# A change to a kernel

A Trainium2 kernel in raw Bass. Each change is traced through the code before it is run; then its result is given, and at the end why.

## The inputs

From the reference program:

~~~python
kernel_name = 'mk_conv_attn_hybrid_d2_conv_nchw384_bd3b13'
~~~

The reference program's inputs, by name, type and shape:

~~~text
x: float32 [8, 384, 32, 32]
L0_conv_norm_w: float32 [384]
L0_conv_in_proj_w: float32 [768, 384]
L0_conv_conv1d_w: float32 [384, 4]
L0_conv_conv1d_b: float32 [384]
L0_conv_x_proj_w: float32 [56, 384]
L0_conv_dt_proj_w: float32 [384, 24]
L0_conv_dt_proj_b: float32 [384]
L0_conv_A_log: float32 [384, 16]
L0_conv_D_param: float32 [384]
L0_conv_out_proj_w: float32 [384, 384]
L0_conv_scale_mod: float32 [1]
L0_conv_dw_w: float32 [384, 3, 3]
L0_conv_dw_b: float32 [384]
L0_conv_res_scale: float32 [1]
L1_attn_Wq: float32 [384, 384]
L1_attn_bq: float32 [384]
L1_attn_Wk: float32 [384, 384]
L1_attn_bk: float32 [384]
L1_attn_Wv: float32 [384, 384]
L1_attn_bv: float32 [384]
L1_attn_Wo: float32 [384, 384]
L1_attn_bo: float32 [384]
L1_ffn_c_fc_1: float32 [1536, 32]
L1_ffn_c_fc_2: float32 [1, 12]
L1_ffn_c_proj_1: float32 [32, 1536]
L1_ffn_c_proj_2: float32 [12, 1]
~~~

## The kernel

This version passes the check below. Parts that the changes do not touch are left out, as marked.

~~~python
from contextlib import ExitStack
import concourse.bass as bass
from concourse import mybir
F32 = mybir.dt.float32
BF16 = mybir.dt.bfloat16
ALU = mybir.AluOpType
ACT = mybir.ActivationFunctionType
AX = mybir.AxisListType.X
NB, C, HH, WW = 8, 384, 32, 32
L = HH * WW
KT = C // 128
HALF = L // 2
NS = 16
NTAP = 4
RANK = 24
NH, DH = 6, 64
QT = L // 128
FF = 1536
NF = FF // 128
KI = 32
WP = WW + 2
UP = L + 2 * (NTAP - 1)
ROWS = 2 * NS * KT
DROWS = NS * KT
VK = KT - 1
NG2 = 2 * NS
NHB = 5
YIN = 16 * 2 * NS
LAG = 2
(V_NW, V_CB, V_DTB, V_D, V_DWB, V_BQ, V_BK, V_BV, V_BO) = range(9)
V_CW, V_DW, V_A = 9, 13, 22
NV = V_A + NS
GROUPS = []
# ... lines 34 to 40 left out
NG = len(GROUPS)
# ... lines 42 to 59 left out
    out, at = [[] for _ in range(ROWS)], 0.0
    for kind, n, w in ITEMS:
# ... lines 62 to 64 left out
SLOTS = slots()
NEXT = ("next_square", "next_mean", "next_norm")
CROWDED = [n for n in range(1, NG + 1) if any({("values", n - 1), ("scores", n)} <= set(row) for row in SLOTS)]
# ... lines 68 to 71 left out
def hybrid_block(nc, x, chan, scal, k128, k32, w_in, w_x, w_dt, w_out, wq, wk, wv, wo, fc1, fc2, pr1, pr2, kept, bc_rows, out):
    with ExitStack() as ctx:
        def sb(name, shape, dt=F32):
            return ctx.enter_context(nc.sbuf_tensor(name, shape, dt))
        def sem(name):
            return ctx.enter_context(nc.semaphore(name))
        vec = sb("vec", [128, KT, NV])
# ... lines 79 to 83 left out
        rs_col, g_col, eps6, eps5, bq_s = tiny[:, 0:1], tiny[:, 1:2], tiny[:, 2:3], tiny[:, 3:4], tiny[:, 4:7]
        xp_w = sb("xp_w", [128, KT, 56])
        w_qp, w_ko, v_w = (sb(n, [128, KT, C]) for n in ("w_qp", "w_ko", "v_w"))
        q_w, op_w = w_qp, w_qp
# ... lines 88 to 95 left out
        stat = sb("stat", [128, 3, 4])
# ... lines 97 to 102 left out
        hb = [sb(f"hb{i}", [128, L]) for i in range(NHB)]
# ... lines 104 to 106 left out
        dtr = [narrow[32:32 + RANK, :], narrow[96:96 + RANK, :]]
        rr = narrow[64:64 + KI, :]
        fc_raw, fc_part = (t[:, 0:2, :].rearrange("p k t -> p (k t)")[:, 0:FF] for t in (zs, y))
        early = du_f[:, 0, 0:256]
        xa = sb("xa", [128, KT, L])
# ... lines 112 to 115 left out
        prob = sb("prob", [128, L])
# ... lines 117 to 125 left out
        gate = du_f
        soft = [[hb[0], hb[1], hb[2]], [tiled(area1)[:, k, :] for k in range(KT)]]
        uc = [uc_f, uc_b]
# ... lines 129 to 131 left out
        lnx_of = [xn1, xn2]
# ... lines 133 to 135 left out
        ctxk = xn_area[:, :].rearrange("p (j c) -> p j c", j=QT)
        hid = area0[:, 0:2 * FGRP * HALF].rearrange("p (s f t) -> p s f t", s=2, f=FGRP)
        pBC = [ctx.enter_context(nc.psum_tensor(f"pBC{i}", [128, L], F32)) for i in range(2)]
        pW = ctx.enter_context(nc.psum_tensor("pW", [128, 4, HALF], F32))
        bc_raw = [pt[64 * d:64 * d + 32, :] for d in range(2)]
# ... lines 141 to 147 left out
        pad_zero, sq_ready, ms_ready, ms_log, rstd_ready, xn_ready, ip_ready, ip_evac = (
            sem(n) for n in ("pad_zero", "sq_ready", "ms_ready", "ms_log", "rstd_ready", "xn_ready", "ip_ready",
                             "ip_evac"))
        dw_step, dwt_ready, dwp_step, sig_ready, loc_ready, xres_ready, cv_step, uc_ready = (
            sem(n) for n in ("dw_step", "dwt_ready", "dwp_step", "sig_ready", "loc_ready", "xres_ready",
                             "cv_step", "uc_ready"))
        xd_ready, xd_evac, yd_ready = (sem(n) for n in ("xd_ready", "xd_evac", "yd_ready"))
        dt_ready, relu_done, sp_abs, sp_exp, sp_ready, delta_ready, du_ready = (
            sem(n) for n in ("dt_ready", "relu_done", "sp_abs", "sp_exp", "sp_ready", "delta_ready", "du_ready"))
        da_ready, m1_done, scan_done, m2_done = (
            sem(n) for n in ("da_ready", "m1_done", "scan_done", "m2_done"))
        y_in = [sem(f"y_in{k}") for k in range(KT)]
        bc_out = [sem(f"bc_out{d}") for d in range(2)]
        b_in = [sem(f"b_in{i}") for i in range(2)]
        c_in = [sem(f"c_in{i}") for i in range(2)]
# ... lines 163 to 170 stand in the diff
        ct_ready, ct_evac, wo_ready, wo_add = (sem(n) for n in ("ct_ready", "ct_evac", "wo_ready", "wo_add"))
        xr_ready, xr_step, fc_ready, h_ready, r_done, r_evac, fo_ready, x2_ready = (
            sem(n) for n in ("xr_ready", "xr_step", "fc_ready", "h_ready", "r_done", "r_evac", "fo_ready",
                             "x2_ready"))
        LOG_EXP = "natural_log_exp_and_others"
        def at(per, b, n):
            v = b * per + n
            return max(v, 0) if isinstance(v, int) else v
        def alone(b):
            return isinstance(b, int) and b == NB
        def scores_bank(b, n):
# ... lines 182 to 187 stand in the diff
            iteration(0, True, False, True)
            with eng.Fori(1, NB - 1) as b:
                iteration(b, True, True, True)
            iteration(NB - 1, True, True, False)
            iteration(NB, False, True, False)
        def rows():
            return [(r, r // DROWS, r % DROWS // KT, r % KT) for r in range(ROWS)]
# ... lines 195 to 298 left out
        def _(pe):
            pe.wait_ge(consts_in, NCONST)
            rep = prob[0:12, C:2 * C]
            for k in range(KT):
                pe.matmul(pW[:, 0, k:k + 1], rep[:, 128 * k:128 * k + 128], small[0:12, 2:3], start=True, stop=True)
            pe.matmul(pW[0:KI, 1, 0:C], small[0:12, 3:4].broadcast_to([12, KI]), rep, start=True, stop=True)
            pe.wait_ge(prep_pool, 1)
            pe.matmul(pW[:, 2, 0:2], small[0:1, 32:33].broadcast_to([1, 128]), small[0:1, 0:2],
                      start=True, stop=True).then_inc(prep_pe, 1)
            pe.wait_ge(prep_dve, 1)
            def project(bank, w, cols, src, toks, done):
                for k in range(KT):
                    mm = pe.matmul(bank, w[:, k, cols], src[:, k, toks], start=(k == 0), stop=(k == KT - 1))
                mm.then_inc(done, 1)
            def in_project(b, part):
                if part == 0:
# ... lines 315 to 328 stand in the diff
                                       start=(k == 0), stop=(k == KT - 1))
                    mm.then_inc(ip_ready, 1)
            def average(bank, src, toks, done):
                for k in range(KT):
                    mm = pe.matmul(bank, ones_c, src[:, k, toks], start=(k == 0), stop=(k == KT - 1))
                mm.then_inc(done, 1)
# ... lines 335 to 342 stand in the diff
                for c in range(2):
                    mm = pe.matmul(dt_bank[g][:, c * HALF:(c + 1) * HALF], dt_w[d][:, 128 * k:128 * k + 128],
                                   dtr[d][:, c * HALF:(c + 1) * HALF], start=True, stop=True)
                mm.then_inc(dt_ready, 1)
            def scores(b, n):
                a, bank = b - 1, scores_bank(b, n)
                pe.wait_ge(pj_evac, at(NPJ, a, NPJ))
                if alone(b):
                    pe.wait_ge(m2_done, at(ROWS, a, ROWS))
                    if n >= 2:
                        pe.wait_ge(p_ready, at(NG, a, n - 1))
                elif n:
                    pe.wait_ge(p_ready, at(NG, a, n))
                for h, i, c0 in GROUPS[n]:
# ... lines 357 to 364 left out
                    mm = pe.matmul(bank[:, end - 128:end], ident_bf[:, :], causal_bf[:, :], start=False, stop=True)
                mm.then_inc(s_ready, 1)
            def transpose_prob(b, g):
                a = b - 1
                pe.wait_ge(p_ready, at(NG, a, g + 1))
                for half in range(2):
# ... lines 371 to 374 left out
                    for j in range(4):
                        mm = pe.transpose(prob_bank(b, half)[:, 128 * j:128 * j + 128],
                                          prob[:, half * HALF + 128 * j:half * HALF + 128 * j + 128], ident)
                    mm.then_inc(tr_ready, 1)
            def item(kind, n, b):
# ... lines 380 to 382 left out
                elif kind == "ln_mean":
                    for c in range(2):
                        if n == 0:
                            pe.wait_ge(xa_ready, at(6, a, 6))
                            pe.wait_ge(relu_done, at(6, latest(b), 6))
                            pe.wait_ge(sp_abs, at(6, latest(b), 6))
                        else:
                            pe.wait_ge(wo_add, at(6, a, 6))
                        average(pW[:, 2 * c, :], xa, slice(c * HALF, (c + 1) * HALF), ln_mean)
                elif kind == "ln_var":
                    for c in range(2):
                        pe.wait_ge(ln_sq, at(4, a, 2 * n + c + 1))
                        average(pW[:, 2 * c + 1, :], sq_of[n],
                                slice(c * HALF, (c + 1) * HALF), ln_var)
                elif kind == "proj":
                    if n == 0:
                        pe.wait_ge(q_in, at(16, a, 16))
                    elif n == 6:
# ... lines 401 to 408 stand in the diff
                    if n < 12:
                        m, c = n % 6 // 2, n % 2
                        project(bank, (q_w, k_w)[n // 6], slice(128 * m, 128 * m + 128), xn1,
                                slice(c * HALF, (c + 1) * HALF), pj_ready)
                    else:
                        j = n - 12
                        for k in range(KT):
                            mm = pe.matmul(bank[:, 0:C], xn1[:, k, 128 * j:128 * j + 128], v_w[:, k, :],
                                           start=(k == 0), stop=(k == KT - 1))
                        mm.then_inc(pj_ready, 1)
                elif kind == "scores" and alone(b):
# ... lines 420 to 429 left out
                elif kind == "values":
                    if n:
# ... lines 432 to 435 left out
                        for t, (h, i, c0) in enumerate(GROUPS[g]):
                            for j in range(i + 1):
                                mm = pe.matmul(pW[:, 3, DH * t:DH * t + DH], pt[:, c0 + 128 * j:c0 + 128 * j + 128],
                                               vtok[:, j, DH * h:DH * h + DH], start=(j == 0), stop=(j == i))
                        mm.then_inc(pv_done, 1)
                elif kind == "ctx_t":
                    m, c = n // 2, n % 2
                    pe.wait_ge(ctx_ready, at(NG, a, NG))
                    if n >= 4:
                        pe.wait_ge(ct_evac, at(6, a, n - 3))
                    for j in range(4):
                        mm = pe.transpose(pW[:, n % 4, 128 * j:128 * j + 128],
                                          ctxk[:, 4 * c + j, 128 * m:128 * m + 128], ident)
                    mm.then_inc(ct_ready, 1)
                elif kind == "wo":
# ... lines 451 to 453 left out
                    pe.wait_ge(ct_evac, at(6, a, 6))
                    if n >= 4:
                        pe.wait_ge(wo_add, at(6, a, n - 3))
# ... lines 457 to 464 stand in the diff
                                           xn2[:, k, c * HALF:(c + 1) * HALF], start=(k == 0), stop=(k == KT - 1))
                        mm.then_inc(xr_ready, 1)
                elif kind == "mlp":
                    c, q = n // (NFG + 1), n % (NFG + 1)
                    g = c * NFG + q
                    toks = slice(c * HALF, (c + 1) * HALF)
                    def hidden():
# ... lines 472 to 476 left out
                        for f in range(FGRP):
# ... lines 478 to 480 left out
                            mm = pe.matmul(pW[:, f, :], fc_bf[0:2 * KI, 128 * ft:128 * ft + 128],
# ... lines 482 to 485 left out
                    if q >= 1:
# ... lines 487 to 489 left out
                        for f in range(FGRP):
                            ft = FGRP * (q - 1) + f
                            mm = pe.matmul(pW[0:KI, 3, :], pr_w[:, ft, :], hid[:, (g - 1) % 2, f, :],
                                           start=(ft == 0), stop=(ft == NF - 1))
                        mm.then_inc(r_done, 1)
                elif kind == "mlp_out":
                    pe.wait_ge(r_evac, at(2, a, n + 1))
                    for m in range(KT):
                        mm = pe.matmul(pW[:, m, :], kout_w[:, 128 * m:128 * m + 128],
                                       rr[:, n * HALF:(n + 1) * HALF], start=True, stop=True)
                    mm.then_inc(fo_ready, 1)
                elif kind == "next_mean":
                    pe.wait_ge(x2_ready, at(2, b, 0))
                    pe.wait_ge(xd_evac, at(4, b + 1, 0))
                    pe.wait_ge(sq_ready, at(3, b + 1, 3))
                    for c in range(2):
                        average(pW[:, c, :], xsq, slice(c * HALF, (c + 1) * HALF), ms_ready)
            def iteration(b, layer0, layer1, more):
                if layer0:
# ... lines 509 to 526 stand in the diff
                    if more:
                        if not layer1:
                            item("next_mean", 0, b)
                        in_project(b + 1, 0)
                    for t in range(6):
                        m, c = t // 2, t % 2
                        if t == 0:
                            pe.wait_ge(yz_ready, at(3, b, 3))
                            pe.wait_ge(op_in, at(16, b, 16))
# ... lines 536 to 544 stand in the diff
                        item(kind, i, b)
            samples(pe, iteration)
        @block.scalar
        def _(act):
            act.wait_ge(consts_in, NCONST)
            act.wait_ge(prep_pool, 3)
            act.activation(vec[:, :, V_A:V_A + NS], vec[:, :, V_A:V_A + NS], ACT.Exp).then_inc(prep_act, 1)
            act.copy(ident_bf[:, :], ident)
            act.copy(causal_bf[:, :], early[:, 0:128]).then_inc(prep_act, 1)
# ... lines 554 to 564 stand in the diff
                act.wait_ge(dt_ready, at(6, b, 3 * d + k + 1))
                act.activation(soft[d][k][:, :], dt_bank[KT * d + k][:, :], ACT.Abs,
                               bias=vec[:, k, V_DTB:V_DTB + 1]).then_inc(sp_abs, 1)
            def soft_exp(b, d, k):
                act.wait_ge(sp_abs, at(6, b, 3 * d + k + 1))
                act.activation(soft[d][k][:, :], soft[d][k][:, :], ACT.Exp, scale=-1.0).then_inc(sp_exp, 1)
            def soft_log(b, d, k):
                act.wait_ge(sp_exp, at(6, b, 3 * d + k + 1))
                act.activation(soft[d][k][:, :], soft[d][k][:, :], ACT.Ln, bias=1.0).then_inc(sp_ready, 1)
            def decay(b, r):
                d, k = r // DROWS, r % KT
                n = r % DROWS // KT
                act.wait_ge(m2_done, at(ROWS, b, r - 1))
                if r % DROWS < KT:
                    act.wait_ge(delta_ready, at(6, b, 3 * d + k + 1))
                act.activation(pBC[r % 2][:, :], delta[d][:, k, :], ACT.Exp,
                               scale=vec[:, k, V_A + n:V_A + n + 1]).then_inc(da_ready, 1)
            def tap(b, j):
                if j == 0:
                    act.wait_ge(xn_ready, at(3, b, 3))
                    act.wait_ge(m1_done, at(ROWS, b, 0))
                    for k in range(KT):
                        act.wait_ge(y_in[k], at(YIN, b, 0))
# ... lines 588 to 597 stand in the diff
                    act.wait_ge(ip_ready, at(12, b, t + 1))
                    act.wait_ge(pad_zero, at(6, b, 6))
                    act.copy(up[:, m, NTAP - 1 + c * HALF:NTAP - 1 + (c + 1) * HALF], pW[:, t % 4, :])\
# ... lines 601 to 606 stand in the diff
                act.wait_ge(pj_evac, at(NPJ, a, NPJ))
                if h >= 2:
                    act.wait_ge(s_ready, at(NG, a, LAST[h - 2] + 1))
                act.copy(q_pad[h % 2][p0:p0 + DH, :], qT[p0:p0 + DH, h // 2, :]).then_inc(qp_ready, 1)
            def item(kind, n, b, early):
                a = b - 1
                if kind == "step_bc" and early:
                    narrow_copies(b, 1)
                elif kind == "step_in" and not early:
                    soft_abs(b, 1, n)
                    soft_exp(b, 1, n)
                    act.wait_ge(kept_out, at(16, b, 16))
                    act.activation(delta[1][:, n, :], dt_bank[KT + n][:, :], ACT.Relu,
                                   bias=vec[:, n, V_DTB:V_DTB + 1]).then_inc(relu_done, 1)
                elif kind == "step_log" and not early:
                    for k in range(KT):
                        soft_log(b, 1, k)
                elif kind == "ln_var" and early:
                    for c in range(2):
                        if n == 0:
                            act.wait_ge(du_ready, at(6, latest(b), 3))
                        act.wait_ge(ln_xc, at(4, a, 2 * n + c + 1))
                        toks = slice(c * HALF, (c + 1) * HALF)
                        act.activation(sq_of[n][:, :, toks], lnx_of[n][:, :, toks], ACT.Square).then_inc(ln_sq, 1)
                elif kind == "ln_scale" and early:
                    if n == 0:
                        act.wait_ge(bc_out[0], at(16, latest(b), 16))
# ... lines 634 to 645 stand in the diff
                    bank = pW[:, n % 4, :]
                    if n < 12:
                        m, c = n % 6 // 2, n % 2
                        toks = slice(c * HALF, (c + 1) * HALF)
                        if n >= 6:
                            act.wait_ge(delta_ready, at(6, latest(b), 6))
                        if n < 6:
                            ev = act.activation(qT[:, m, toks], bank, ACT.Identity, bias=bq_s[:, m:m + 1], scale=0.125)
                        else:
                            ev = act.activation(kT[:, m, toks], bank, ACT.Identity, bias=vec[:, m, V_BK:V_BK + 1])
                    else:
                        ev = act.copy(vtok[:, n - 12, :], bank[:, 0:C])
                    ev.then_inc(pj_evac, 1)
                elif kind == "scores" and early:
# ... lines 660 to 665 stand in the diff
                        for half in range(2):
                            act.wait_ge(tr_ready, at(2 * NG, a, 2 * g + half + 1))
                            if g:
                                act.wait_ge(pv_done, at(NG, a, g))
                            act.copy(pt[:, half * HALF:(half + 1) * HALF], prob_bank(b, half)).then_inc(pt_ready, 1)
                    if n < NG:
# ... lines 672 to 680 stand in the diff
                            st = 2 * (n % 2) + t
                            end = c0 + 128 * (i + 1)
# ... lines 683 to 688 stand in the diff
                    act.activation(ctxT[:, m, c * HALF:(c + 1) * HALF], pW[:, n % 4, :], ACT.Identity,
                                   bias=vec[:, m, V_BV:V_BV + 1]).then_inc(ct_evac, 1)
                elif kind == "mlp_in" and not early:
                    act.wait_ge(xr_ready, at(2, a, 2))
                    act.wait_ge(pv_done, at(NG, a, NG))
                    act.copy(xr_a, pS).then_inc(xr_step, 1)
                elif kind == "mlp" and not early:
                    c, q = n // (NFG + 1), n % (NFG + 1)
                    g = c * NFG + q
                    if q < NFG:
# ... lines 699 to 701 left out
                        act.activation(hid[:, g % 2, :, :], pW[:, 0:FGRP, :], ACT.Gelu).then_inc(h_ready, 1)
# ... lines 703 to 707 left out
                elif kind == "next_square" and early:
                    act.wait_ge(xn_in, at(16, b + 1, 16))
                    act.wait_ge(xr_ready, at(2, b, 0))
                    act.wait_ge(cv_step, at(24, b + 1, 0))
                    for k in range(KT):
                        act.activation(xsq[:, k, :], xnext[:, k, :], ACT.Square).then_inc(sq_ready, 1)
                elif kind == "next_mean" and not early:
                    act.wait_ge(ms_ready, at(2, b + 1, 2))
                    act.wait_ge(tr_ready, at(2 * NG, b, 0))
                    act.activation(rstd[:, :], pS, ACT.Ln, bias=eps6).then_inc(ms_log, 1)
                    act.wait_ge(ms_log, at(1, b + 1, 1))
                    act.activation(rstd[:, :], rstd[:, :], ACT.Exp, scale=-0.5).then_inc(rstd_ready, 1)
            def iteration(b, layer0, layer1, more):
                if layer0:
                    if isinstance(b, int) and b == 0:
                        act.preload_act_table_set(LOG_EXP)
# ... lines 724 to 755 stand in the diff
                            item(kind, i, b, True)
                        if r + 1 < ROWS:
                            decay(b, r + 1)
# ... lines 759 to 771 left out
        def _(dve):
# ... lines 773 to 799 left out
            def relu(b, k):
                dve.wait_ge(sp_abs, at(6, b, k + 1))
                dve.wait_ge(da_ready, at(ROWS, b, 0))
                dve.tensor_scalar(delta[0][:, k, :], dt_bank[k][:, :], vec[:, k, V_DTB:V_DTB + 1], 0.0,
                                  ALU.add, ALU.max).then_inc(relu_done, 1)
            def soft_sum(b, d, k):
                dve.wait_ge(relu_done, at(6, b, 3 * d + k + 1))
                dve.wait_ge(sp_ready, at(6, b, 3 * d + k + 1))
                dve.tensor_tensor(delta[d][:, k, :], delta[d][:, k, :], soft[d][k][:, :], ALU.add)\
                   .then_inc(delta_ready, 1)
            def times_u(b, d, k):
                dve.wait_ge(delta_ready, at(6, b, 3 * d + k + 1))
                if d == 0:
                    dve.wait_ge(m1_done, at(ROWS, b, 0))
                    dve.wait_ge(xres_ready, at(3, b, 3))
                else:
                    dve.wait_ge(yd_ready, at(6, b, 6))
                dve.tensor_tensor(du[d][:, k, :], delta[d][:, k, :], uc[d][:, k, :], ALU.mult).then_inc(du_ready, 1)
            def depthwise(b, lo, hi):
                for step in range(lo, hi):
                    j, k = step // VK, step % VK
                    win = xnp[:, k, j // 3:j // 3 + HH, j % 3:j % 3 + WW]
                    acc = gate[:, k, :].rearrange("p (h w) -> p h w", w=WW)
                    w = vec[:, k, V_DW + j:V_DW + j + 1]
                    if j == 0:
                        dve.wait_ge(xn_ready, at(3, b, k + 1))
                        dve.tensor_scalar(acc, win, w, vec[:, k, V_DWB:V_DWB + 1], ALU.mult, ALU.add)\
                           .then_inc(dw_step, 1)
                    else:
                        dve.wait_ge(dw_step, at(9 * VK, b, step - VK + 1))
                        dve.scalar_tensor_tensor(out=acc, in0=win, scalar=w, in1=acc, op0=ALU.mult,
                                                 op1=ALU.add).then_inc(dw_step, 1)
            def finish(b, t):
                m, c = t // 2, t % 2
                toks = slice(c * HALF, (c + 1) * HALF)
# ... lines 835 to 841 stand in the diff
                    d, j, k = step // 12, step % 12 // KT, step % KT
                    off = j if d == 0 else 2 * (NTAP - 1) - j
                    src, w = up[:, k, off:off + L], vec[:, k, V_CW + j:V_CW + j + 1]
                    if j == 0:
                        dve.wait_ge(ip_evac, at(12, b, 2 * k + 2))
                        dve.wait_ge(xn_ready, at(3, b, 3))
                        dve.wait_ge(m1_done, at(ROWS, b, 0))
                        dve.tensor_scalar(uc[d][:, k, :], src, w, None, ALU.mult).then_inc(cv_step, 1)
                    else:
                        dve.wait_ge(cv_step, at(24, b, step - 2))
                        dve.scalar_tensor_tensor(out=uc[d][:, k, :], in0=src, scalar=w, in1=uc[d][:, k, :],
                                                 op0=ALU.mult, op1=ALU.add).then_inc(cv_step, 1)
            def skip(b, d):
                for k in range(KT):
                    dve.wait_ge(uc_ready, at(6, b, 3 * d + k + 1))
                    dcol = vec[:, k, V_D:V_D + 1]
                    if d == 0:
                        dve.wait_ge(op_ready, at(6, b, 0))
                        dve.tensor_scalar(y[:, k, :], uc[0][:, k, :], dcol, None, ALU.mult).then_inc(yd_ready, 1)
                    else:
                        dve.wait_ge(yd_ready, at(6, b, k + 1))
                        dve.scalar_tensor_tensor(out=y[:, k, :], in0=uc[1][:, k, :], scalar=dcol,
                                                 in1=y[:, k, :], op0=ALU.mult, op1=ALU.add).then_inc(yd_ready, 1)
# ... lines 865 to 870 left out
            def output_row(b, r, n, k, d):
# ... lines 872 to 875 left out
                dve.tensor_tensor(hb[r % NHB][:, :], pBC[r % 2][:, :], c_row[g % 2][:, :], ALU.mult)\
                   .then_inc(m2_done, 1)
            def item(kind, n, b, early):
                a = b - 1
                if kind == "step_sum" and not early:
                    soft_sum(b, 1, n)
                    times_u(b, 1, n)
                elif kind == "ln_mean" and not early:
                    for c in range(2):
                        toks = slice(c * HALF, (c + 1) * HALF)
                        if n == 0:
                            dve.wait_ge(ip_ready, at(12, latest(b), 12))
                        dve.wait_ge(ln_mean, at(4, a, 2 * n + c + 1))
                        dve.tensor_tensor(lnx_of[n][:, :, toks], xa[:, :, toks],
# ... lines 890 to 900 stand in the diff
                        dve.wait_ge(p_ready, at(NG, a, n - 1))
                    for t, (h, i, c0) in enumerate(GROUPS[n]):
                        st = 2 * (n % 2) + t
                        mx = dve.tensor_reduce(stat[:, 0, st:st + 1], scores_bank(b, n)[:, c0:c0 + 128 * (i + 1)], AX, ALU.max,
                                               negate=True)
                    mx.then_inc(nmax_ready, 1)
                elif (kind == "scores" and early == (n not in CROWDED) and n >= 2
                      or kind == "values" and not early and n == NG):
# ... lines 909 to 921 stand in the diff
                    dve.wait_ge(wo_ready, at(6, a, n + 1))
                    dve.scalar_tensor_tensor(out=xa[:, m, toks], in0=pW[:, n % 4, :], scalar=vec[:, m, V_BO:V_BO + 1],
                                             in1=xa[:, m, toks], op0=ALU.add, op1=ALU.add).then_inc(wo_add, 1)
                elif kind == "mlp_in" and not early:
# ... lines 926 to 933 left out
                elif kind == "mlp_out" and not early:
                    toks = slice(n * HALF, (n + 1) * HALF)
# ... lines 936 to 938 left out
                elif kind == "next_norm" and early:
# ... lines 940 to 946 left out
                    for k in range(KT):
                        dve.scalar_tensor_tensor(out=xnp[:, k, 1:1 + HH, 1:1 + WW],
                                                 in0=xnext[:, k, :].rearrange("p (h w) -> p h w", w=WW),
                                                 scalar=vec[:, k, V_NW:V_NW + 1],
                                                 in1=rstd[:, :].rearrange("p (h w) -> p h w", w=WW),
                                                 op0=ALU.mult, op1=ALU.mult).then_inc(xn_ready, 1)
            def iteration(b, layer0, layer1, more):
# ... lines 954 to 982 stand in the diff
                        scan_row(b, r, n, k, d)
                        output_row(b, r, n, k, d)
                        for kind, i in beside(r, layer1, more):
# ... lines 986 to 997 left out
        def _(pool):
            pool.memset(small[0:1, 32:33], 1.0).then_inc(prep_pool, 1)
            pool.memset(narrow[:, :], 0.0).then_inc(prep_pool, 1)
            pool.memset(stat[:, :, :], 0.0).then_inc(prep_pool, 1)
            def item(kind, n, b):
                a = b - 1
                if (kind, n) == ("proj", 14):
                    pool.wait_ge(pj_ready, at(NPJ, a, 12))
                    pool.memset(q_pad[0], 0.0).then_inc(pad_e, 1)
# ... lines 1007 to 1018 stand in the diff
                    pool.wait_ge(b_in[g % 2], at(16 * NS, b, 16 * (g // 2 + 1)))
                if n == 0:
# ... lines 1021 to 1023 left out
                pool.tensor_tensor(hb[r % NHB][:, :], du[d][:, k, :], b_row[g % 2][:, :], ALU.mult)\
                    .then_inc(m1_done, 1)
            def sum_row(b, r):
                k = r % KT
                pool.wait_ge(m2_done, at(ROWS, b, r + 1))
# ... lines 1029 to 1032 left out
                pool.dma_start(y[:, k, :], hb[r % NHB][:, :], accum_op=ALU.add).then_inc(y_in[k], 16)
            def iteration(b, layer0, layer1, more):
                if layer0:
# ... lines 1036 to 1042 stand in the diff
                        pool.wait_ge(x_in, at(16, b, 16))
                        pool.tensor_tensor(xres[:, k, :], xres[:, k, :], gate[:, k, :], ALU.add).then_inc(xres_ready, 1)
                    for r, d, n, k in rows():
# ... lines 1046 to 1050 left out
                    for r in range(ROWS - LAG, ROWS):
                        sum_row(b, r)
                    for k in range(KT):
                        pool.wait_ge(y_in[k], at(YIN, b, YIN))
                        pool.wait_ge(ip_evac, at(12, b, 12))
# ... lines 1056 to 1080 left out
    at = {n[8:]: np.asarray(v) for n, v in inputs.items() if n.startswith("L1_attn_")}
# ... lines 1082 to 1112 left out
~~~

## The check

Each version is built for the chip and then run in the instruction-level simulator with its race detector on. The run must end, and the outputs must be finite and agree with the reference within bounds. A version can fail by a data race, a semaphore race, a deadlock, NaN or inf, wrong values, a read of memory that it has not written, or a refusal by the build. The simulator fills memory that was never written with NaN and refuses most reads of bytes that still belong to an earlier tile. The race detector takes semaphore waits and drains, with what follows from them, as order. Queue order serves between TensorE's matmuls and transposes, except in the row-tile case below; on another engine it does not order a compute instruction's write after an earlier compute instruction's read, whatever the distance. It also counts as data races, when nothing orders them, two engines on one PSUM bank and 32-partition quadrant, reads included; two matmuls from different row tiles of one tiling mode into one bank and quadrant; and two Pool instructions in which different Q7 cores both read or both write the same 16 partitions, the cores being counted from each operand's start partition. A wait on an engine's compute instruction covers its earlier compute instructions. Most reads of SBUF or PSUM bytes last written under another tensor's name are refused, padding included.

## Change 1, to the kernel above

~~~diff
--- before.py
+++ after.py
@@ -163,8 +163,8 @@
         q_in, k_in, v_in, op_in, o_in = (sem(n) for n in ("q_in", "k_in", "v_in", "op_in", "o_in"))
         pad_e, pad_o, qp_ready = (sem(n) for n in ("pad_e", "pad_o", "qp_ready"))
         yz_ready, op_ready, xa_ready = (sem(n) for n in ("yz_ready", "op_ready", "xa_ready"))
-        ln_mean, ln_xc, ln_sq, ln_var, ln_log, ln_rs, ln_xn, ln_xp = (
-            sem(n) for n in ("ln_mean", "ln_xc", "ln_sq", "ln_var", "ln_log", "ln_rs", "ln_xn", "ln_xp"))
+        ln_mean, ln_xc, ln_sq, ln_var, ln_log, ln_rs, ln_xn = (
+            sem(n) for n in ("ln_mean", "ln_xc", "ln_sq", "ln_var", "ln_log", "ln_rs", "ln_xn"))
         pj_ready, pj_evac, s_ready, nmax_ready, p_ready, tr_ready, pt_ready, pv_done, rinv_ready, ctx_ready = (
             sem(n) for n in ("pj_ready", "pj_evac", "s_ready", "nmax_ready", "p_ready", "tr_ready", "pt_ready",
                              "pv_done", "rinv_ready", "ctx_ready"))
@@ -182,6 +182,8 @@
             return pBC[0] if alone(b) and n % 2 else pS
         def prob_bank(b, half):
             return pBC[1][:, half * HALF:(half + 1) * HALF] if alone(b) else pW[:, 2 + half, :]
+        def out_bank(t):
+            return pBC[t // 2][:, t % 2 * HALF:(t % 2 + 1) * HALF] if t < 4 else pW[:, t - 4, :]
         def latest(b):
             return min(b, NB - 1) if isinstance(b, int) else b
         def samples(eng, iteration):
@@ -315,14 +317,15 @@
                     pe.wait_ge(xn_ready, at(3, b, 3))
                     pe.wait_ge(rstd_ready, at(1, b, 1))
                     pe.wait_ge(win_in, 16 if isinstance(b, int) else at(16, b, 0))
-                else:
-                    pe.wait_ge(xa_ready, at(6, b, 0))
                 for t in range(6 * part, 6 * part + 6):
                     m, c = t // 2, t % 2
                     if t % 6 >= 4:
                         pe.wait_ge(ip_evac, at(12, b, t - 3))
+                    elif t >= 8:
+                        pe.wait_ge(relu_done, at(6, b, 3))
+                        pe.wait_ge(sp_abs, at(6, b, 3))
                     elif t >= 6:
-                        pe.wait_ge(ip_evac, at(12, b, 6))
+                        pe.wait_ge(xd_evac, at(4, b, 2))
                     for k in range(KT):
                         mm = pe.matmul(pW[:, t % 4, :], ip_w[:, k, 128 * m:128 * m + 128],
                                        xnp[:, k, 1 + 16 * c:17 + 16 * c, 1:1 + WW],
@@ -335,8 +338,8 @@
             def step_size(b, d, k):
                 g = KT * d + k
                 pe.wait_ge(xd_evac, at(4, b, (1, 1, 2, 4, 4, 4)[g]))
-                if g < 2:
-                    pe.wait_ge(m2_done, at(ROWS, b, 0))
+                if g < 3:
+                    pe.wait_ge(xa_ready, at(6, b, 0))
                 if g >= 4:
                     pe.wait_ge(relu_done, at(6, b, g - 1))
                     pe.wait_ge(sp_abs, at(6, b, g - 1))
@@ -401,8 +404,7 @@
                         pe.wait_ge(k_in, at(16, a, 16))
                     elif n == 12:
                         pe.wait_ge(v_in, at(16, a, 16))
-                    pe.wait_ge(ln_xn, at(2, a, 1))
-                    pe.wait_ge(ln_xp, at(2, a, 1))
+                    pe.wait_ge(ln_xn, at(4, a, 2))
                     if n >= 4:
                         pe.wait_ge(pj_evac, at(NPJ, a, n - 3))
                     bank = pW[:, n % 4, :]
@@ -457,8 +459,7 @@
                     project(pW[:, n % 4, :], o_w, slice(128 * m, 128 * m + 128), ctxT,
                             slice(c * HALF, (c + 1) * HALF), wo_ready)
                 elif kind == "mlp_in":
-                    pe.wait_ge(ln_xn, at(2, a, 2))
-                    pe.wait_ge(ln_xp, at(2, a, 2))
+                    pe.wait_ge(ln_xn, at(4, a, 4))
                     for c in range(2):
                         for k in range(KT):
                             mm = pe.matmul(pW[:, c, :], kin_w[:, k, :],
@@ -509,18 +510,18 @@
                     if isinstance(b, int) and b == 0:
                         item("next_mean", 0, -1)
                         in_project(0, 0)
-                    in_project(b, 1)
-                    pe.wait_ge(ip_evac, at(12, b, 12))
                     for d in range(2):
+                        pe.wait_ge(ip_evac, at(12, b, 6 + 6 * d))
                         pe.wait_ge(uc_ready, at(6, b, 3 * d + 3))
                         for c in range(2):
                             for k in range(KT):
-                                mm = pe.matmul(pW[0:56, 2 * d + c, :], xp_w[:, k, :],
+                                mm = pe.matmul(pW[0:56, 2 - 2 * d + c, :], xp_w[:, k, :],
                                                uc[d][:, k, c * HALF:(c + 1) * HALF], start=(k == 0), stop=(k == KT - 1))
                         mm.then_inc(xd_ready, 1)
                         if d == 0:
                             for k in range(KT):
                                 step_size(b, 0, k)
+                            in_project(b, 1)
                     for r, d, n, k in rows():
                         for kind, i in beside(r, layer1, more):
                             item(kind, i, b)
@@ -536,9 +537,8 @@
                             pe.wait_ge(x2_ready, at(2, b, 0))
                             if more:
                                 pe.wait_ge(ip_evac, at(12, b + 1, 6))
-                        if t >= 4:
-                            pe.wait_ge(xa_ready, at(6, b, t - 3))
-                        project(pW[:, t % 4, :], op_w, slice(128 * m, 128 * m + 128), y,
+                            pe.wait_ge(m2_done, at(ROWS, b, ROWS))
+                        project(out_bank(t), op_w, slice(128 * m, 128 * m + 128), y,
                                 slice(c * HALF, (c + 1) * HALF), op_ready)
                 else:
                     for kind, i in ALONE:
@@ -554,11 +554,10 @@
             act.wait_ge(prep_dve, 1)
             def narrow_copies(b, d):
                 act.wait_ge(xd_ready, at(2, b, d + 1))
-                act.copy(dtr[d], pW[32:56, 2 * d:2 * d + 2, :].rearrange("p b t -> p (b t)")).then_inc(xd_evac, 1)
-                act.copy(bc_raw[d], pW[0:32, 2 * d:2 * d + 2, :].rearrange("p b t -> p (b t)")).then_inc(xd_evac, 1)
+                act.copy(dtr[d], pW[32:56, 2 - 2 * d:4 - 2 * d, :].rearrange("p b t -> p (b t)")).then_inc(xd_evac, 1)
+                act.copy(bc_raw[d], pW[0:32, 2 - 2 * d:4 - 2 * d, :].rearrange("p b t -> p (b t)")).then_inc(xd_evac, 1)
             def soft_abs(b, d, k):
                 if d == 0:
-                    act.wait_ge(dwp_step, at(8, b, 8))
                     act.wait_ge(delta_ready, at(6, b, 0))
                 else:
                     act.wait_ge(cv_step, at(24, b, 24))
@@ -588,10 +587,15 @@
                 if j > 2:
                     act.wait_ge(dwp_step, at(8, b, j - 2))
                 win = xnp[:, VK, j // 3:j // 3 + HH, j % 3:j % 3 + WW]
-                dst = gate[:, VK, :] if j == 0 else hb[j % 2][:, :]
+                dst = gate[:, VK, :] if j == 0 else hb[3 + j % 2][:, :]
                 act.activation(dst.rearrange("p (h w) -> p h w", w=WW), win, ACT.Identity,
                                bias=vec[:, VK, V_DWB:V_DWB + 1] if j == 0 else 0.0,
                                scale=vec[:, VK, V_DW + j:V_DW + j + 1]).then_inc(dwt_ready, 1)
+            def silu_u(b, d):
+                for k in range(KT):
+                    act.wait_ge(cv_step, at(24, b, 12 * d + 9 + k + 1))
+                    act.activation(uc[d][:, k, :], uc[d][:, k, :], ACT.Silu,
+                                   bias=vec[:, k, V_CB:V_CB + 1]).then_inc(uc_ready, 1)
             def copy_u(b):
                 for t in range(6):
                     m, c = t // 2, t % 2
@@ -601,6 +605,14 @@
                         .then_inc(ip_evac, 1)
                     if t >= 3:
                         tap(b, t - 3)
+            def scale_ctx(b, g):
+                a, st = b - 1, 2 * (g % 2)
+                act.wait_ge(rinv_ready, at(NG, a, g + 1))
+                act.wait_ge(pv_done, at(NG, a, g + 1))
+                for t, (h, i, c0) in enumerate(GROUPS[g]):
+                    cx = act.activation(ctxk[:, i, DH * h:DH * h + DH], pW[:, 3, DH * t:DH * t + DH], ACT.Identity,
+                                        scale=stat[:, 2, st + t:st + t + 1])
+                cx.then_inc(ctx_ready, 1)
             def pad_query(b, h):
                 a, p0 = b - 1, DH * (h % 2)
                 act.wait_ge(pad_o if h % 2 else pad_e, at(1, a, 1))
@@ -634,12 +646,10 @@
                         act.wait_ge(bc_out[1], at(16, latest(b), 16))
                     for c in range(2):
                         act.wait_ge(ln_var, at(4, a, 2 * n + c + 1))
-                        act.activation(prob[:, c * HALF:(c + 1) * HALF], pW[:, 2 * c + 1, :], ACT.Ln,
-                                       bias=eps5).then_inc(ln_log, 1)
+                        act.activation(pW[:, 2 * c + 1, :], pW[:, 2 * c + 1, :], ACT.Ln, bias=eps5).then_inc(ln_log, 1)
                     for c in range(2):
                         act.wait_ge(ln_log, at(4, a, 2 * n + c + 1))
-                        act.activation(prob[:, c * HALF:(c + 1) * HALF], prob[:, c * HALF:(c + 1) * HALF], ACT.Exp,
-                                       scale=-0.5).then_inc(ln_rs, 1)
+                        act.activation(pW[:, 2 * c + 1, :], pW[:, 2 * c + 1, :], ACT.Exp, scale=-0.5).then_inc(ln_rs, 1)
                 elif kind == "proj" and not early:
                     act.wait_ge(pj_ready, at(NPJ, a, n + 1))
                     act.wait_ge(ln_var, at(4, a, 2))
@@ -660,6 +670,8 @@
                     for h in range(NH):
                         if n == (max(0, FIRST[h] - 2) if h < 2 else LAST[h - 2] + 1):
                             pad_query(b, h)
+                    if n not in CROWDED and n >= 2:
+                        scale_ctx(b, n - 2)
                 elif kind == "values" and early:
                     if n:
                         g = n - 1
@@ -672,9 +684,6 @@
                         act.wait_ge(nmax_ready, at(NG, a, n + 1))
                         if n:
                             act.wait_ge(tr_ready, at(2 * NG, a, 2 * n))
-                        else:
-                            act.wait_ge(ln_xn, at(2, a, 1))
-                            act.wait_ge(ln_xp, at(2, a, 1))
                         if n >= 2:
                             act.wait_ge(ctx_ready, at(NG, a, n - 1))
                         for t, (h, i, c0) in enumerate(GROUPS[n]):
@@ -683,6 +692,10 @@
                             ex = act.activation(prob[:, c0:end], scores_bank(b, n)[:, c0:end], ACT.Exp, bias=stat[:, 0, st:st + 1],
                                                 accum_out=stat[:, 1, st:st + 1])
                         ex.then_inc(p_ready, 1)
+                elif kind == "scores" and n in CROWDED and n >= 2:
+                    scale_ctx(b, n - 2)
+                elif kind == "values" and not early and n == NG:
+                    scale_ctx(b, NG - 1)
                 elif kind == "ctx_t" and not early:
                     m, c = n // 2, n % 2
                     act.wait_ge(ct_ready, at(6, a, n + 1))
@@ -724,32 +737,35 @@
                         item("next_square", 0, -1, True)
                         item("next_mean", 0, -1, False)
                         copy_u(0)
+                    tap(b, 3)
+                    tap(b, 4)
+                    silu_u(b, 0)
+                    tap(b, 5)
+                    tap(b, 6)
+                    narrow_copies(b, 0)
+                    tap(b, 7)
+                    tap(b, 8)
+                    act.preload_act_table_set(LOG_EXP)
+                    for k in range(KT):
+                        soft_abs(b, 0, k)
+                    for k in range(KT):
+                        soft_exp(b, 0, k)
+                    for k in range(KT):
+                        soft_log(b, 0, k)
+                    for k in range(KT):
+                        if k < VK:
+                            act.wait_ge(dw_step, at(9 * VK, b, 8 * VK + k + 1))
+                        else:
+                            act.wait_ge(dwp_step, at(8, b, 8))
+                        act.activation(gate[:, k, :], gate[:, k, :], ACT.Sigmoid).then_inc(sig_ready, 1)
                     for t in range(6, 12):
                         m, c = t // 2 - 3, t % 2
                         act.wait_ge(ip_ready, at(12, b, t + 1))
                         act.wait_ge(yz_ready, at(3, b, 0))
                         act.activation(zs[:, m, c * HALF:(c + 1) * HALF], pW[:, t % 4, :], ACT.Silu)\
                             .then_inc(ip_evac, 1)
-                        tap(b, t - 3)
-                    for d in range(2):
-                        for k in range(KT):
-                            act.wait_ge(cv_step, at(24, b, 12 * d + 9 + k + 1))
-                            act.activation(uc[d][:, k, :], uc[d][:, k, :], ACT.Silu,
-                                           bias=vec[:, k, V_CB:V_CB + 1]).then_inc(uc_ready, 1)
-                    narrow_copies(b, 0)
-                    for k in range(KT):
-                        if k < VK:
-                            act.wait_ge(dw_step, at(9 * VK, b, 8 * VK + k + 1))
-                        else:
-                            act.wait_ge(dwp_step, at(8, b, 8))
-                        act.activation(gate[:, k, :], gate[:, k, :], ACT.Sigmoid).then_inc(sig_ready, 1)
+                    silu_u(b, 1)
                     act.preload_act_table_set(LOG_EXP)
-                    for k in range(KT):
-                        soft_abs(b, 0, k)
-                    for k in range(KT):
-                        soft_exp(b, 0, k)
-                    for k in range(KT):
-                        soft_log(b, 0, k)
                     decay(b, 0)
                     for r, d, n, k in rows():
                         for kind, i in beside(r, layer1, more):
@@ -835,7 +851,7 @@
                 dve.wait_ge(op_ready, at(6, b, t + 1))
                 dve.wait_ge(kept_in, at(16, b, 16))
                 dve.wait_ge(out_dma, at(16, b, 0))
-                dve.scalar_tensor_tensor(out=xa[:, m, toks], in0=pW[:, t % 4, :], scalar=g_col,
+                dve.scalar_tensor_tensor(out=xa[:, m, toks], in0=out_bank(t), scalar=g_col,
                                          in1=xres[:, m, toks], op0=ALU.mult, op1=ALU.add).then_inc(xa_ready, 1)
             def causal(b, lo, hi):
                 for step in range(lo, hi):
@@ -890,11 +906,12 @@
                                           pW[:, 2 * c:2 * c + 1, :].broadcast_to([128, KT, HALF]),
                                           ALU.subtract).then_inc(ln_xc, 1)
                 elif kind == "ln_scale" and not early:
-                    toks = slice(0, HALF)
-                    dve.wait_ge(ln_rs, at(4, a, 2 * n + 1))
-                    dve.tensor_tensor(lnx_of[n][:, :, toks], lnx_of[n][:, :, toks],
-                                      prob[:, toks].unsqueeze(1).broadcast_to([128, KT, HALF]), ALU.mult)\
-                       .then_inc(ln_xn, 1)
+                    for c in range(2):
+                        toks = slice(c * HALF, (c + 1) * HALF)
+                        dve.wait_ge(ln_rs, at(4, a, 2 * n + c + 1))
+                        dve.tensor_tensor(lnx_of[n][:, :, toks], lnx_of[n][:, :, toks],
+                                          pW[:, 2 * c + 1:2 * c + 2, :].broadcast_to([128, KT, HALF]), ALU.mult)\
+                           .then_inc(ln_xn, 1)
                 elif kind == "values" and early and n < NG:
                     dve.wait_ge(s_ready, at(NG, a, n + 1))
                     if n >= 2:
@@ -909,13 +926,9 @@
                     g = n - 2 if kind == "scores" else n - 1
                     st, nt = 2 * (g % 2), len(GROUPS[g])
                     dve.wait_ge(p_ready, at(NG, a, g + 1))
+                    if g >= 2:
+                        dve.wait_ge(ctx_ready, at(NG, a, g - 1))
                     dve.reciprocal(stat[:, 2, st:st + nt], stat[:, 1, st:st + nt]).then_inc(rinv_ready, 1)
-                    dve.wait_ge(rinv_ready, at(NG, a, g + 1))
-                    dve.wait_ge(pv_done, at(NG, a, g + 1))
-                    for t, (h, i, c0) in enumerate(GROUPS[g]):
-                        cx = dve.tensor_scalar(ctxk[:, i, DH * h:DH * h + DH], pW[:, 3, DH * t:DH * t + DH],
-                                               stat[:, 2, st + t:st + t + 1], None, ALU.mult)
-                    cx.then_inc(ctx_ready, 1)
                 elif kind == "wo" and not early:
                     m, c = n // 2, n % 2
                     toks = slice(c * HALF, (c + 1) * HALF)
@@ -954,29 +967,26 @@
                 if layer0:
                     if isinstance(b, int) and b == 0:
                         item("next_norm", 0, -1, True)
-                    depthwise(b, 0, 16)
-                    for t in range(6):
-                        if not (isinstance(b, int) and b == 0):
+                    depthwise(b, 0, 8)
+                    causal(b, 0, 12)
+                    if not (isinstance(b, int) and b == 0):
+                        for t in range(6):
                             finish(b - 1, t)
-                        if t == 0:
-                            depthwise(b, 16, 18)
-                        else:
-                            causal(b, 2 * t - 2, 2 * t)
-                    causal(b, 10, 24)
-                    skip(b, 0)
-                    skip(b, 1)
+                    depthwise(b, 8, 18)
+                    for k in range(KT):
+                        relu(b, k)
+                    causal(b, 12, 24)
+                    for k in range(KT):
+                        soft_sum(b, 0, k)
                     for k in range(KT):
                         dve.wait_ge(sig_ready, at(3, b, k + 1))
                         acc = gate[:, k, :].rearrange("p (h w) -> p h w", w=WW)
                         dve.scalar_tensor_tensor(out=acc, in0=acc, scalar=rs_col, in1=xnp[:, k, 1:1 + HH, 1:1 + WW],
                                                  op0=ALU.mult, op1=ALU.mult).then_inc(loc_ready, 1)
-                    for k in range(KT):
-                        relu(b, k)
-                    for k in range(KT):
-                        soft_sum(b, 0, k)
-                        if k:
-                            times_u(b, 0, k - 1)
-                    times_u(b, 0, KT - 1)
+                    skip(b, 0)
+                    skip(b, 1)
+                    for k in range(KT):
+                        times_u(b, 0, k)
                     for r, d, n, k in rows():
                         for kind, i in beside(r, layer1, more):
                             item(kind, i, b, True)
@@ -1007,12 +1017,6 @@
                 elif (kind, n) == ("scores", 0):
                     pool.wait_ge(pj_ready, at(NPJ, a, NPJ))
                     pool.memset(q_pad[1], 0.0).then_inc(pad_o, 1)
-                elif kind == "ln_scale":
-                    toks = slice(HALF, L)
-                    pool.wait_ge(ln_rs, at(4, a, 2 * n + 2))
-                    pool.tensor_tensor(lnx_of[n][:, :, toks], lnx_of[n][:, :, toks],
-                                       prob[:, toks].unsqueeze(1).broadcast_to([128, KT, HALF]), ALU.mult)\
-                        .then_inc(ln_xp, 1)
             def input_row(b, r, n, k, d):
                 g = NS * d + n
                 if k == 0:
@@ -1036,7 +1040,7 @@
                     for j in range(1, 9):
                         pool.wait_ge(dwt_ready, at(9, b, j + 1))
                         pool.wait_ge(dwp_step, at(8, b, j - 1))
-                        pool.tensor_tensor(gate[:, VK, :], gate[:, VK, :], hb[j % 2][:, :], ALU.add)\
+                        pool.tensor_tensor(gate[:, VK, :], gate[:, VK, :], hb[3 + j % 2][:, :], ALU.add)\
                             .then_inc(dwp_step, 1)
                     for k in range(KT):
                         pool.wait_ge(loc_ready, at(3, b, k + 1))
~~~

### Trace

1. Hunks in order.
 - `ln_xp` goes.
 - `out_bank(t)` is added: pBC halves for t 0..3, pW 0 and 1 for t 4, 5.
 - `in_project` part 1 gets new waits; `step_size` waits `xa_ready` for g<3.
 - `proj` and `mlp_in` wait on `ln_xn` alone, now 4 per sample.
 - The PE iteration puts the x projection of d=0 in pW 2,3 and d=1 in pW 0,1, with `in_project(b, 1)` between; the output projection uses `out_bank`.
 - ACT: `narrow_copies` banks follow, `soft_abs` drops `dwp_step`, taps use hb[3], hb[4], `silu_u` and `scale_ctx` are new, layernorm Ln/Exp work in place in pW, two exp waits go, and the iteration is reordered.
 - DVE: `finish` reads `out_bank`, `ln_scale` does both halves, the context scale leaves, and the iteration is reordered.
 - Pool: `ln_scale` leaves, taps read hb[3], hb[4].

2. In-projection banks. Part 0 uses t%4 = 0,1,2,3,0,1. PE then waits `ip_evac` 12b+6 before d=0 writes pW[0:56, 2:4], so t=2,3 are evacuated. Part 1 takes banks 2,3,0,1,2,3. t=6,7 wait `xd_evac` 4b+2, both narrow copies out of banks 2,3. t=8,9 wait `relu_done` and `sp_abs` 6b+3, so all three readers of each d=0 dt bank are finished. t=10,11 wait `ip_evac` 12b+7 and 8. The d=1 projection waits `ip_evac` 12b+12 and writes banks 0,1. Every reuse has a reader's wait.

3. dt banks. The `dt_bank` list is left out; the old waits `(1, 1, 2, 4, 4, 4)` with `g < 2` on `m2_done` fit pBC[0], pBC[1], then pW 0:2, and the new relu wait for t>=8 fits the same. g=2 writes pW 0:2 after `ip_evac` 6 (t=4,5) and after `xa_ready` 6b. g=3 to 5 follow `xd_evac` 4b+4, which follows `ip_evac` 12, so both bank pairs are free of in-projection data; g=4,5 keep their relu/abs waits.

4. Output projection in pBC. At t=0 PE waits `m2_done` ROWS, the last read of pBC by DVE, and `ip_evac` of b+1 for pW 0,1 (or `x2_ready` where no more samples follow). Six separate banks need no reuse wait inside the loop. DVE `finish` reads them; the next writers are `step_size` g=0..2, behind `xa_ready` 6b. `decay(b,0)` writes pBC[0] behind `delta_ready` 1, hence behind relu. At b=NB, layernorm waits `xa_ready` 6a+6 and scores follow it. `finish` has one PSUM input, which VectorE allows.

5. Does the new order deadlock? ACT: taps 3,4; `silu_u(b,0)` needs `cv_step` 10..12. DVE reaches them with `depthwise(0,8)` and `causal(0,12)`, which need only `ip_evac` up to 6 and norms. PE projects, ACT copies, PE `step_size` needs `xa_ready` 6b; DVE runs `finish` straight after causal, needing `op_ready` of b-1. ACT then does `soft_abs`; DVE after `depthwise(8,18)` does relu on `sp_abs`. PE is released for t=8. ACT sigmoid needs `dw_step` 17,18 and `dwp_step` 8; Pool gets all nine taps before that. ACT evacuates t=6.. and releases t=10. DVE `causal(12,24)` precedes `silu_u(b,1)`; `skip(b,1)` waits for it. `times_u` waits `xres_ready`, fed by `loc_ready`, issued earlier. No cycle appears.

6. Taps in hb[3], hb[4]. `tap(b,0)` waits every `y_in[k]` at YIN·b, so the previous rows' hb reads are over. `tap(j)` for j>2 waits `dwp_step` j-2, the Pool add that read the same buffer: j=3 writes hb[4], last read by add 1. `soft[0]` is hb[0..2], disjoint, so the dropped `dwp_step` wait protects nothing there. Pool's later rows r=3,4 follow `loc_ready` 3, which follows `sig_ready` and `dwp_step` 8. Rows 0..2 reuse hb[0..2] after `du_ready`-type waits (partly left out), downstream of `soft_sum`.

7. Layernorm in PSUM. Ln writes bank 2c+1 in place after `ln_var`; Exp waits `ln_log`; DVE multiplies after `ln_rs` 2n+c+1 with one PSUM operand. ACT's c=1 Exp touches bank 3 while DVE reads bank 1. PE's next use of banks 1,3 is proj n=1,3, behind `ln_xn` 4a+2, both halves. For n=1 it is 4a+4 before `mlp_in`. The bound matches two increments per norm.

8. prob. The layernorm used to write all of prob; now it does not. Is something in it read unwritten by the transposes? Causal tiles total 6·36 = 216 blocks over 8 per group, 27 groups, with two stat slots per group: six 7-rows alone and 42 others in pairs make exactly 27 full groups. The builder of GROUPS is left out, but full packing covers all 1024 columns. For reuse, exp n=0 follows `nmax_ready` and so `s_ready`, after the earlier PE transposes; the Trainium skill states that matmuls complete in program order.

9. `scale_ctx` on ACT. Reciprocal g waits `p_ready` g+1 and, for g>=2, `ctx_ready` g-1, which covers the read of stat slot 2 by group g-2. Exp n waits `ctx_ready` n-1, incremented by `scale_ctx(n-2)`, issued at scores n, earlier on the same queue. Early or late follows CROWDED exactly as DVE's reciprocal does: in a row holding values n-1 and scores n, ACT first copies pt (early), then scales late. Between them `decay(r+1)` needs `m2_done` only to r, so DVE is not held in a circle. The last, g=NG-1, is at values NG late; g=NG-2 belongs to scores NG, since CROWDED ranges to NG.

10. Could ACT block at scores n before its own pt copy at values n-1? That needs scores n to come first in SLOTS or ALONE. PE scores n outside the last iteration waits `p_ready` n, produced by ACT values n-1, which fits values n-1 first or in the same row. ALONE and the scalar tail are left out, so this residual risk stays open.

11. ctxk and bank 3. ACT now writes ctxk after `pv_done`, itself after all xn1 projection reads; `ctx_t` waits `ctx_ready` NG. Bank 3 passes between PE and ACT under `pv_done`, `ctx_ready` and `pt_ready`. `ctx_ready` has one incrementing engine again.

12. relu writes delta[0] earlier, behind `da_ready` ROWS·b, the previous decay reads. Any address aliases are left out; `sp_abs` places it after PE's previous-iteration work.

13. Forecast: no printed line shows a fault. The riskiest new access is PE's t=8 write over the dt bank, closed by the `relu_done` and `sp_abs` waits; the main doubt is the unseen ALONE order around `scale_ctx`, a deadlock if it went wrong. A pass is expected.

Verdict before the run: it passes the check (chance of passing: 77 in 100).

### Result

The version passed the check. It also gave the right result on a Trainium2 chip.

## Why change 1 passed

A near version deadlocked:

~~~text
DeadlockException: Deadlock detected!
simulate(): machine quiescent with 13 timeline(s) still parked — deadlock:
  Core 0: ACT waits for PE, PE waits for ACT.
  The program has branches, so an instruction said to be still to come may never run.
  Core 0: ACT is stuck at I-6043 (EventSemaphore, just before kernel.py:680): tr_ready (Sem174) is 3 and must be >= 4. PE I-1783 (Matmult, kernel.py:379) adds 1 on each pass of its loop, and PE is stuck in that loop at I-1820; 161 more instructions would add to it.
[cut]
~~~

From that version to this one:

~~~diff
--- before.py
+++ after.py
@@ -671,4 +671,6 @@
                         if n == (max(0, FIRST[h] - 2) if h < 2 else LAST[h - 2] + 1):
                             pad_query(b, h)
+                    if n not in CROWDED and n >= 2:
+                        scale_ctx(b, n - 2)
                 elif kind == "values" and early:
                     if n:
@@ -691,5 +693,5 @@
                                                 accum_out=stat[:, 1, st:st + 1])
                         ex.then_inc(p_ready, 1)
-                elif kind == "scores" and early == (n not in CROWDED) and n >= 2:
+                elif kind == "scores" and n in CROWDED and n >= 2:
                     scale_ctx(b, n - 2)
                 elif kind == "values" and not early and n == NG:
~~~

The change moves the context scaling from DVE to ACT, so ACT must issue `scale_ctx(b, n - 2)` for every scores item from 2 on. In ACT's `item`, `elif kind == "scores" and early:` stands first and takes every early call. The printed version puts the uncrowded case inside it: `if n not in CROWDED and n >= 2: scale_ctx(b, n - 2)`. The later `elif kind == "scores" and n in CROWDED and n >= 2:` is reached only on late calls.

The near version had only the later `elif`, with `early == (n not in CROWDED)`. Early calls never reached it and late ones matched only crowded n, so uncrowded groups were never scaled and `ctx_ready` missed their increments.

Its message has ACT waiting for `tr_ready` of 4. In `at(2 * NG, a, 2 * g + half + 1)` with a = 0, that is g = 1, half = 1, ahead of the `pt` copy. That transpose writes `pW[:, 3, :]`, the bank holding group 0's values until `scale_ctx(b, 0)` reads them. PE therefore likely waits for `ctx_ready` there. The printed part of the message does not name PE's semaphore, and the wait before the transposes is left out.

The rule comes from the code: in an if/elif chain the first true branch wins. That PE and ACT wait on each other is the message's.

The trace in hindsight. The forecast was right. Step 9 decided it, but only in part: it says early or late "follows CROWDED exactly as DVE's reciprocal does" and never tests which branch of ACT's chain an early call enters.

Step 2, "all three readers of each d=0 dt bank": the printed code has two readers per `dt_bank` entry, the Abs in `soft_abs` and DVE's `relu`; the waits at 6b+3 cover both for all three entries. Step 4, "or `x2_ready` where no more samples follow": at t == 0 PE waits `x2_ready` in both cases, and `ip_evac` in addition if `more`. Step 5, "need only `ip_evac` up to 6 and norms": `causal` also waits `m1_done` at ROWS·b.

Steps 3, 6, 8, 10, 11 and 12 rest partly on left-out lines (`dt_bank`, later rows, GROUPS, ALONE, PE's bank 3 wait, aliases). The pass settles, for the simulator, step 10's doubt about order and the open alias in step 12.

To carry over. When work moves to another engine's if/elif dispatch, check for each kind and early/late value which branch is taken first, and that every increment the old engine made is still issued once.
